# A change to a kernel

A Trainium2 kernel in Tile for eight cores. Each change is traced through the code before it is run; then its result is given, and at the end why.

## The inputs

From the reference program:

~~~python
kernel_name = 'mk_seq_preln_d1_jaxref_r8_8ba3ef'
~~~

The reference program's inputs, by name, type and shape, before any split over the cores:

~~~text
L0_attn_x: bfloat16 [4, 1024, 128]
L0_attn_Wq: bfloat16 [128, 128]
L0_attn_bq: bfloat16 [128]
L0_attn_Wk: bfloat16 [128, 128]
L0_attn_bk: bfloat16 [128]
L0_attn_Wv: bfloat16 [128, 128]
L0_attn_bv: bfloat16 [128]
L0_attn_Wo: bfloat16 [128, 128]
L0_attn_bo: bfloat16 [128]
L0_ffn_Wg: bfloat16 [128, 8]
L0_ffn_Ws1: bfloat16 [128, 256]
L0_ffn_Ws3: bfloat16 [128, 256]
L0_ffn_Ws2: bfloat16 [256, 128]
L0_ffn_We1: bfloat16 [8, 128, 256]
L0_ffn_We3: bfloat16 [8, 128, 256]
L0_ffn_We2: bfloat16 [8, 256, 128]
~~~

## The kernel

This version passes the check below.

~~~python
from contextlib import ExitStack
import ml_dtypes
import numpy as np
from concourse import bass, mybir
BF = mybir.dt.bfloat16
FH = mybir.dt.float16
F32 = mybir.dt.float32
ACT = mybir.ActivationFunctionType
ALU = mybir.AluOpType
ENG = mybir.EngineType
EPS = 1e-5
H, NS = 16, 4
MASKED = -60000.0
SCALE = 1.0 / float(np.sqrt(8.0))
def input_shard_spec():
    return {"L0_attn_x": (("core_a", "core_b"), None, None)}
def kernel(tc, ins, outs):
    nc = tc.nc
    out = outs[0]
    x = ins["L0_attn_x"]
    par = nc.gpsimd.partition_id() & 1
    par_pe = {}
    k = np.arange(128)[:, None]
    i = np.arange(64)[None, :]
    masks = np.stack([np.where(k <= 2 * i + p, 0.0, MASKED) for p in range(2)], 0).astype(np.float16)
    mask_d = nc.inline_tensor(masks, name="causal_masks")
    hm = np.zeros((128, H, 128), np.float16)
    for h in range(H):
        hm[8 * h : 8 * h + 8, h, :] = 1.0
    hm_d = nc.inline_tensor(hm, name="head_masks")
    eyes = np.stack([np.eye(128, dtype=ml_dtypes.bfloat16).view(np.float16), np.eye(128, dtype=np.float16)], 1)
    id_d = nc.inline_tensor(eyes, name="idents_bf_fh")
    sel = np.zeros((8, 8, 128), np.float16)
    for e in range(8):
        sel[e, e, :] = 1.0
    sel_d = nc.inline_tensor(sel, name="expert_sel")
    with ExitStack() as st:
        cp = st.enter_context(tc.sbuf_pool(name="const", bufs=1))
        wk = st.enter_context(tc.sbuf_pool(name="work", bufs=2))
        pp = st.enter_context(tc.sbuf_pool(name="probs", bufs=8))
        sm = st.enter_context(tc.sbuf_pool(name="small", bufs=4))
        ff = st.enter_context(tc.sbuf_pool(name="ffn", bufs=4))
        psS = st.enter_context(tc.psum_pool(name="psS", bufs=2))
        psA = st.enter_context(tc.psum_pool(name="psA", bufs=1))
        fb = st.enter_context(tc.sbuf_pool(name="ffnb", bufs=18))
        tl = st.enter_context(tc.sbuf_pool(name="tail", bufs=10))
        psH = st.enter_context(tc.psum_pool(name="psH", bufs=2))
        x_sb = cp.tile([128, 8, 128], BF, name="x_sb")
        xv = x[0].rearrange("(s p) d -> p s d", p=128)
        idents = cp.tile([128, 2, 128], FH, name="idents")
        ident, idh = idents[:, 0, :].bitcast(BF), idents[:, 1, :]
        wraw = cp.tile([128, 4, 128], BF, name="wraw")
        bqk = cp.tile([128, 2], BF, name="bqk")
        hmask = cp.tile([128, H, 128], FH, name="hmask")
        bvo = cp.tile([128, 2, 128], BF, name="bvo")
        cmask = cp.tile([128, 64], FH, name="cmask")
        xq = cp.tile([128, NS, 128], BF, name="xq")
        wg = cp.tile([128, 8], BF, name="wg")
        esel = cp.tile([8, 8, 128], FH, name="esel")
        w1 = cp.tile([128, 9, 256], BF, name="w1")
        w3 = cp.tile([128, 9, 256], BF, name="w3")
        w2 = cp.tile([128, 9, 2, 128], BF, name="w2")
        def attn_in(nm):
            return ins["L0_attn_" + nm]
        def ffn_in(nm):
            return ins["L0_ffn_" + nm]
        nc.sync.dma_start(out=x_sb[:, 0:2, :], in_=xv[:, 0:2, :])
        nc.scalar.dma_start(out=idents[:], in_=id_d[:, :, :])
        nc.sync.dma_start(out=wraw[:, 0, :], in_=attn_in("Wq")[:, :])
        nc.scalar.dma_start(out=wraw[:, 1, :], in_=attn_in("Wk")[:, :])
        nc.sync.dma_start(out=hmask[:, 0:8, :], in_=hm_d[:, 0:8, :])
        nc.sync.dma_start(out=bqk[:, 0:1], in_=attn_in("bq")[:, None])
        nc.sync.dma_start(out=bqk[:, 1:2], in_=attn_in("bk")[:, None])
        nc.gpsimd.dma_start(out=cmask[:], in_=mask_d[bass.ds(par, 1), :, :].rearrange("o k i -> (o k) i"))
        nc.sync.dma_start(out=x_sb[:, 2:4, :], in_=xv[:, 2:4, :])
        nc.sync.dma_start(out=wraw[:, 2, :], in_=attn_in("Wv")[:, :])
        nc.sync.dma_start(out=bvo[:, 0, :], in_=attn_in("bv")[None, :].to_broadcast([128, 128]))
        nc.sync.dma_start(out=hmask[:, 8:16, :], in_=hm_d[:, 8:16, :])
        nc.sync.dma_start(out=x_sb[:, 4:8, :], in_=xv[:, 4:8, :])
        nc.sync.dma_start(out=wraw[:, 3, :], in_=attn_in("Wo")[:, :])
        nc.sync.dma_start(out=bvo[:, 1, :], in_=attn_in("bo")[None, :].to_broadcast([128, 128]))
        nc.gpsimd.dma_start(
            out=xq[:], in_=x[0].rearrange("(j p t) d -> p j t d", p=128, t=2)[:, :, bass.ds(par, 1), :].rearrange("p j t d -> p j (t d)")
        )
        nc.sync.dma_start(out=wg[:], in_=ffn_in("Wg")[:, :])
        nc.sync.dma_start(out=esel[:], in_=sel_d[:, :, :])
        nc.sync.dma_start(out=w1[:, 8, :], in_=ffn_in("Ws1")[:, :])
        nc.sync.dma_start(out=w3[:, 8, :], in_=ffn_in("Ws3")[:, :])
        nc.sync.dma_start(out=w2[:, 8], in_=ffn_in("Ws2").rearrange("(c f) d -> f c d", f=128))
        nc.sync.dma_start(out=w1[:, 0:8, :], in_=ffn_in("We1").rearrange("e d f -> d e f"))
        nc.sync.dma_start(out=w3[:, 0:8, :], in_=ffn_in("We3").rearrange("e d f -> d e f"))
        for c in range(2):
            nc.sync.dma_start(out=w2[:, 0:8, c, :], in_=ffn_in("We2").rearrange("e (c f) d -> c f e d", f=128)[c])
        nhalf = cp.tile([128, 8], F32, name="nhalf")
        vaug = cp.tile([128, 8, H, 9], BF, name="vaug")
        bqkf = cp.tile([128, 2], F32, name="bqkf")
        idf = cp.tile([128, 128], F32, name="idf")
        wT = cp.tile([128, 3, 128], BF, name="wT")
        woT = cp.tile([128, 128], F32, name="woT")
        epst = cp.tile([128, 1], F32, name="epst")
        xn = cp.tile([128, 8, 128], FH, name="xn")
        xT = cp.tile([128, 8, 128], FH, name="xT")
        kT = cp.tile([128, 8, 128], FH, name="kT")
        qm = [cp.tile([128, H, 128], FH, name=f"qm{j}") for j in range(NS)]
        mv = cp.tile([128, 8, 2], F32, name="mv")
        rstd = cp.tile([128, 8], F32, name="rstd")
        xb = cp.tile([128, NS, 128], F32, name="xb")
        osb = [cp.tile([128, 128], BF, name=f"osb{j}") for j in range(NS)]
        every = [cp.tile([128, 8, 128], BF, name=f"every{j}") for j in range(NS)]
        xTq = xT[:].rearrange("p s t -> p (s t)").rearrange("p (j i t) -> p j i t", j=NS, t=2)
        sched = tc.manual_schedule(engines={ENG.PE, ENG.Activation, ENG.DVE, ENG.Pool})
        st.enter_context(sched)
        qs = {}
        def bn(src, mvt):
            stt = sm.tile([128, 6], F32, name="bnst")
            nc.vector.bn_stats(stt[:], src)
            nc.vector.bn_aggr(mvt, stt[:])
        def p_stats(j):
            stt = sm.tile([128, 2, 6], F32, name="bnst2")
            for n in range(2):
                nc.vector.bn_stats(stt[:, n, :], x_sb[:, 2 * j + n, :])
            for n in range(2):
                nc.vector.bn_aggr(mv[:, 2 * j + n, :], stt[:, n, :])
        def p_rstd_pool(j):
            sl = slice(2 * j, 2 * j + 2)
            ve = sm.tile([128, 2], F32, name="ve")
            nc.vector.tensor_scalar_add(ve[:], mv[:, sl, 1], EPS)
            nc.gpsimd.tensor_tensor(rstd[:, sl], ve[:], nhalf[:, 0:2], ALU.pow)
        def p_xn(j, eng):
            for s in (2 * j, 2 * j + 1):
                eng.tensor_scalar(xn[:, s, :], x_sb[:, s, :], mv[:, s, 0:1], rstd[:, s : s + 1], ALU.subtract, ALU.mult)
        def p_xT_mm(j):
            pt = psH.tile([128, 2, 128], FH, tag="hg", name="pt")
            for s in (2 * j, 2 * j + 1):
                nc.tensor.transpose(pt[:, s - 2 * j, :], xn[:, s, :], idh)
            return pt
        def p_xT_cp(j, pt):
            nc.vector.tensor_copy(xT[:, 2 * j : 2 * j + 2, :], pt[:])
        def p_qk_mm(j):
            pk = psH.tile([128, 512], F32, tag="hg", name="pk")
            nc.tensor.matmul(pk[:, 0:128], wT[:, 0, :], xTq[:, j, :, bass.ds(par_pe[0], 1)], start=True, stop=True)
            nc.tensor.matmul(pk[:, 256:512], wT[:, 1, :], xT[:, 2 * j : 2 * j + 2, :], start=True, stop=True)
            return pk
        def p_qk_cp(j, pk):
            q = wk.tile([128, 128], FH, name="q")
            qs[j] = q
            nc.vector.tensor_scalar_add(q[:], pk[:, 0:128], bqkf[:, 0:1])
            kp = pk[:, 256:512].rearrange("p (s t) -> p s t", s=2)
            kt = kT[:, 2 * j : 2 * j + 2, :]
            if j == 0:
                nc.scalar.activation(kt, kp, ACT.Identity, bias=bqkf[:, 1:2])
            else:
                nc.vector.tensor_scalar_add(kt, kp, bqkf[:, 1:2])
        def p_qm(j, eng, h0, n):
            eng.tensor_tensor(qm[j][:, h0 : h0 + n, :], qs[j][:].unsqueeze(1).to_broadcast([128, n, 128]), hmask[:, h0 : h0 + n, :], ALU.mult)
        def p_v_mm(j):
            pv_ = psH.tile([128, 2, 128], F32, tag="hg", name="pvp")
            for s in (2 * j, 2 * j + 1):
                nc.tensor.matmul(pv_[:, s - 2 * j, :], xT[:, s, :], wT[:, 2, :], start=True, stop=True)
            return pv_
        def p_v_cp(j, pv_):
            for s in (2 * j, 2 * j + 1):
                nc.vector.tensor_tensor(
                    vaug[:, s, :, 0:8],
                    pv_[:, s - 2 * j, :].rearrange("p (h d) -> p h d", h=H),
                    bvo[:, 0, :].rearrange("p (h d) -> p h d", h=H),
                    ALU.add,
                )
        def p_wT_mm(n):
            pw = psH.tile([128, 128], BF, tag="hg", name="pw")
            nc.tensor.transpose(pw[:], wraw[:, n, :], ident)
            return pw
        def p_wT_cp(n, pw):
            nc.vector.tensor_copy(woT[:] if n == 3 else wT[:, n, :], pw[:])
        units = []
        for j in range(NS):
            order = [2 * j, 2 * j + 1] + list(range(2 * j))
            for kb in order:
                if kb == 2 * j + 1:
                    units.append((j, kb, list(range(16)), 64))
                else:
                    units.append((j, kb, list(range(8)), 0))
                    units.append((j, kb, list(range(8, 16)), 0))
        n_u = len(units)
        s_tiles, p_tiles, pv_t = {}, {}, {}
        last_of = {j: max(u for u in range(n_u) if units[u][0] == j) for j in range(NS)}
        pv_left = {j: sum(len(un[2]) for un in units if un[0] == j) for j in range(NS)}
        pv_first = {j: True for j in range(NS)}
        def e_qk(u):
            j, kb, heads, c0 = units[u]
            n = len(heads)
            s = psS.tile([128, 1024], F32, tag="S", name="S")
            s_tiles[u] = s
            for g in range(2):
                hs = heads[g * n // 2 : (g + 1) * n // 2]
                m = kb >= 2 * j
                nc.tensor.matmul(
                    s[:, 512 * g : 512 * (g + 1)], kT[:, kb, :], qm[j][:, hs[0] : hs[-1] + 1, c0:128], start=True, stop=not m
                )
                if m:
                    sv = s[:, 512 * g : 512 * (g + 1)].rearrange("p (h q) -> p h q", h=n // 2)[:, :, 0:64]
                    nc.tensor.matmul(sv, idh, cmask[:].unsqueeze(1).to_broadcast([128, n // 2, 64]), start=False, stop=True)
        def e_exp(u):
            j, kb, heads, c0 = units[u]
            n, w = len(heads), 128 - c0
            p = pp.tile([128, n, w], BF, tag="P", name="P")
            p_tiles[u] = p
            nc.scalar.activation(p[:], s_tiles.pop(u)[:].rearrange("p (h q) -> p h q", h=n), ACT.Exp, scale=SCALE)
        def e_pv(u):
            j, kb, heads, c0 = units[u]
            if j not in pv_t:
                pv_t[j] = psA.tile([128, H, 9], F32, tag="pv", name="pv")
            p = p_tiles.pop(u)
            for a, h in enumerate(heads):
                pv_left[j] -= 1
                nc.tensor.matmul(
                    pv_t[j][c0:128, h, :], p[:, a, :], vaug[:, kb, h, :], start=pv_first[j], stop=pv_left[j] == 0, skip_group_check=True
                )
                pv_first[j] = False
        x1s, x2Ts, ys = {}, {}, {}
        def misc(shape, dt, name):
            return psA.tile(shape, dt, tag="misc", name=name)
        attn = {}
        def normalise(j):
            pv = pv_t[j]
            rl = sm.tile([128, H], F32, name="rl")
            a = wk.tile([128, H, 8], F32, name="a")
            attn[j] = a
            return [
                lambda: nc.vector.reciprocal(rl[:], pv[:, :, 8]),
                lambda: nc.vector.tensor_tensor(a[:], pv[:, :, 0:8], rl[:].unsqueeze(2).to_broadcast([128, H, 8]), ALU.mult),
            ]
        def g_post(j):
            a = attn[j]
            yield []
            pt = misc([128, 128], F32, "pat")
            nc.tensor.transpose(pt[:], a[:].rearrange("p h d -> p (h d)"), idf[:])
            yield None
            aT = wk.tile([128, 128], F32, name="aT")
            yield [lambda: nc.vector.tensor_copy(aT[:], pt[:])]
            po = misc([128, 128], F32, "po")
            nc.tensor.matmul(po[:], aT[:], woT[:], start=True, stop=True)
            yield None
            x1 = wk.tile([128, 128], F32, name="x1")
            x1s[j] = x1
            mv2 = sm.tile([128, 2], F32, name="mv2")
            stt = sm.tile([128, 6], F32, name="bnst")
            ve = sm.tile([128, 1], F32, name="ve2")
            yield [
                lambda: nc.vector.tensor_tensor(x1[:], po[:], xb[:, j, :], ALU.add),
                lambda: nc.vector.bn_stats(stt[:], x1[:]),
                lambda: nc.vector.bn_aggr(mv2[:], stt[:]),
                lambda: nc.vector.tensor_scalar_add(ve[:], mv2[:, 1:2], EPS),
            ]
            r2 = sm.tile([128, 1], F32, name="r2")
            nc.gpsimd.tensor_tensor(r2[:], ve[:], nhalf[:, 0:1], ALU.pow)
            yield None
            xn2 = wk.tile([128, 128], FH, name="xn2")
            yield [lambda: nc.vector.tensor_scalar(xn2[:], x1[:], mv2[:, 0:1], r2[:], ALU.subtract, ALU.mult)]
            pt2 = misc([128, 128], FH, "pt2")
            nc.tensor.transpose(pt2[:], xn2[:], idh)
            yield None
            x2T = wk.tile([128, 9, 128], FH, name="x2T")
            x2Ts[j] = x2T
            yield [lambda: nc.vector.tensor_copy(x2T[:, 8, :], pt2[:])]
            pg = misc([128, 8], F32, "pg")
            pgs[j] = pg
            nc.tensor.matmul(pg[:], x2T[:, 8, :], wg[:], start=True, stop=True)
            yield None
        pgs, ths = {}, {}
        def e_gate(j):
            ths[j] = sm.tile([128, 8], F32, name="th")
            nc.scalar.activation(ths[j][:], pgs.pop(j)[:], ACT.Tanh, scale=0.5)
        def topk(th):
            g = sm.tile([128, 8], F32, name="g")
            m8 = sm.tile([128, 8], F32, name="m8")
            den = sm.tile([128, 1], F32, name="den")
            rest = sm.tile([128, 8], F32, name="rest")
            rden = sm.tile([128, 1], F32, name="rden")
            seln = sm.tile([128, 8], F32, name="seln")
            wgt = sm.tile([128, 8], FH, name="wgt")
            return wgt, [
                lambda: nc.vector.tensor_scalar(g[:], th[:], 0.5, 0.5, ALU.mult, ALU.add),
                lambda: nc.vector.max(m8[:], g[:]),
                lambda: nc.vector.memset(m8[:, 2:8], -1.0),
                lambda: nc.vector.tensor_tensor(den[:], m8[:, 0:1], m8[:, 1:2], ALU.add),
                lambda: nc.vector.match_replace(rest[:], m8[:], g[:], 0.0),
                lambda: nc.vector.reciprocal(rden[:], den[:]),
                lambda: nc.vector.tensor_tensor(seln[:], g[:], rest[:], ALU.subtract),
                lambda: nc.vector.tensor_scalar(wgt[:], seln[:], rden[:], None, ALU.mult),
            ]
        def g_route(j):
            wgt, ops = topk(ths[j])
            yield ops
            pwt = misc([8, 128], FH, "pwt")
            nc.tensor.transpose(pwt[:], wgt[:], idh)
            yield None
            wgT = sm.tile([8, 128], FH, name="wgT")
            yield [lambda: nc.vector.tensor_copy(wgT[:], pwt[:])]
            x2T = x2Ts[j]
            for c in range(2):
                pb = misc([128, 4, 128], F32, "pb")
                for e in range(4):
                    nc.tensor.matmul(pb[:, e, :], esel[:, 4 * c + e, :], wgT[:], start=True, stop=True)
                yield None
                yield [
                    lambda pb=pb, c=c: nc.vector.tensor_tensor(
                        x2T[:, 4 * c : 4 * c + 4, :], pb[:], x2T[:, 8, :].unsqueeze(1).to_broadcast([128, 4, 128]), ALU.mult
                    )
                ]
                todo.extend((j, e) for e in range(4 * c, 4 * c + 4))
            yield None
        def run(gen):
            for r in gen:
                for op in r or ():
                    op()
        def mm_h(o, j, e):
            for f in range(2):
                nc.tensor.matmul(o[:, f, :], w1[:, e, 128 * f : 128 * f + 128], x2Ts[j][:, 8, :], start=True, stop=True)
        def mm_g(o, j, e):
            for f in range(2):
                nc.tensor.matmul(o[:, f, :], w3[:, e, 128 * f : 128 * f + 128], x2Ts[j][:, e, :], start=True, stop=True)
        def mm_y(j, b, e, first, last):
            for f in range(2):
                nc.tensor.matmul(ys[j][:], b[:, f, :], w2[:, e, f, :], start=first and f == 0, stop=last and f == 1)
        ORDER = (8, 0, 1, 2, 3, 4, 5, 6, 7)
        prods = {}
        y_done = []
        def f_mm(j, e):
            hg = psH.tile([128, 2, 2, 128], F32, tag="hg", name="hg")
            mm_h(hg[:, 0], j, e)
            mm_g(hg[:, 1], j, e)
            return hg
        def f_tanh(hg):
            t = ff.tile([128, 2, 128], BF, name="t")
            nc.scalar.activation(t[:], hg[:, 0], ACT.Tanh, scale=0.5)
            return t
        def f_prod(j, e, hg, t):
            a = ff.tile([128, 2, 128], BF, name="fa")
            b = fb.tile([128, 2, 128], BF, name="fb")
            prods[j, e] = b[:]
            return [
                lambda: nc.vector.scalar_tensor_tensor(a[:], t[:], 1.0, hg[:, 0], ALU.add, ALU.mult),
                lambda: nc.vector.tensor_tensor(b[:], a[:], hg[:, 1], ALU.mult),
            ]
        def y_part(last):
            return (8, 0, 1, 2, 3) if last == 3 else (4, 5, 6, 7)
        def y_begin(j, last):
            ys[j] = misc([128, 128], F32, "y")
            es = y_part(last)
            for e in es:
                mm_y(j, prods[j, e], e, e == es[0], e == es[-1])
        def y_end(j, last):
            nxt = osb[j] if last == 7 else wk.tile([128, 128], F32, name="x1y")
            nc.vector.scalar_tensor_tensor(nxt[:], ys[j][:], 1.0 / 6.0, x1s[j][:], ALU.mult, ALU.add)
            x1s[j] = nxt
            y_done.append((j, last))
        def e_out(j, k):
            nc.vector.scalar_tensor_tensor(osb[j][:], ys[j][:], k, x1s[j][:], ALU.mult, ALU.add)
        def wide_h(s, j, es):
            for n, e in enumerate(es):
                mm_h(s[:, n], j, e)
        def wide_g(s, j, es):
            for n, e in enumerate(es):
                mm_g(s[:, n], j, e)
        def wide_silu(h, es):
            a = tl.tile([128, len(es), 2, 128], BF, tag="tsilu", name="tsilu")
            nc.scalar.activation(a[:], h[:, 0 : len(es)], ACT.Silu)
            return a
        def wide_prod(a, g, j, es, k):
            b = tl.tile([128, len(es), 2, 128], BF, tag="tprod", name="tprod")
            nc.vector.scalar_tensor_tensor(b[:], a[:], k, g[:, 0 : len(es)], ALU.mult, ALU.mult)
            for n, e in enumerate(es):
                prods[j, e] = b[:, n]
        def wide_tile():
            s = psS.tile([128, 2, 2, 2, 128], F32, tag="S", name="S")
            return s[:, 0], s[:, 1]
        def tail(j, jp, left):
            jobs = [left[n : n + 2] for n in range(0, len(left), 2)]
            for op in normalise(j):
                op()
            post = g_post(j)
            def stage():
                for op in next(post):
                    op()
                next(post)
            def job(es):
                h, g = wide_tile()
                wide_h(h, jp, es)
                wide_g(g, jp, es)
                return es, g, wide_silu(h, es)
            def job_end(es, g, a):
                wide_prod(a, g, jp, es, 2.0)
            stage()
            live = [job(es) for es in jobs[:2]]
            stage()
            stage()
            for jb in live:
                job_end(*jb)
            live = [job(es) for es in jobs[2:4]]
            stage()
            for jb in live[:1]:
                job_end(*jb)
            stage()
            for jb in live[1:]:
                job_end(*jb)
            assert len(jobs) <= 4 and left[-1] == 7
            rest = [e for e in ORDER if e in (4, 5, 6, 7) or (jp, 3) not in y_done]
            e_gate(j)
            hg = psH.tile([128, 2, 1, 2, 128], F32, tag="hg", name="hg8")
            mm_h(hg[:, 0, 0], j, 8)
            mm_g(hg[:, 1, 0], j, 8)
            pairs = [[0, 1], [2, 3], [4, 5], [6, 7]]
            silu = [None] * 4
            h_t, g_t = [None] * 4, [None] * 4
            a8 = wide_silu(hg[:, 0], [8])
            for n in range(2):
                h_t[n], g_t[n] = wide_tile()
                wide_h(h_t[n], j, pairs[n])
                silu[n] = wide_silu(h_t[n], pairs[n])
            route = g_route(j)
            for op in next(route):
                op()
            next(route)
            ys[jp] = psA.tile([128, 128], F32, tag="pv", name="y_prev")
            for e in rest:
                mm_y(jp, prods[jp, e], e, e == rest[0], e == 7)
            wide_prod(a8, hg[:, 1], j, [8], 1.0)
            run(route)
            e_out(jp, 1.0 / 6.0)
            send(jp)
            h_t[2] = psA.tile([128, 2, 2, 128], F32, tag="pv", name="h45")[:]
            wide_h(h_t[2], j, pairs[2])
            silu[2] = wide_silu(h_t[2], pairs[2])
            ys[j] = misc([128, 128], F32, "y")
            mm_y(j, prods[j, 8], 8, True, False)
            for n in range(4):
                if n == 2:
                    g_t[2] = psH.tile([128, 2, 2, 128], F32, tag="hg", name="g45")[:]
                wide_g(g_t[n], j, pairs[n])
                wide_prod(silu[n], g_t[n], j, pairs[n], 1.0)
                if n == 0:
                    h_t[3], g_t[3] = wide_tile()
                    wide_h(h_t[3], j, pairs[3])
                    silu[3] = wide_silu(h_t[3], pairs[3])
                if n > 0:
                    for e in pairs[n - 1]:
                        mm_y(j, prods[j, e], e, False, False)
            for e in pairs[3]:
                mm_y(j, prods[j, e], e, False, e == 7)
            e_out(j, 1.0 / 3.0)
        ov = out.rearrange("b (j p t) d -> j p b t d", j=NS, t=2)
        def send(j):
            inc = cc.remote_dma_broadcast_einops(every[j][:], osb[j][:], remote_sem=cc.sems[j], repeat="R p f -> S p R f")
            cc.wait_inc(cc.sems[j], inc, acquire=[every[j][:]])
            nc.sync.dma_start(out=ov[j], in_=every[j][:].rearrange("p (b t) d -> p b t d", t=2))
        cc = st.enter_context(tc.collective(replica_groups=[list(range(8))], shared_outs=[e[:] for e in every], sems=NS))
        warm = cp.tile([128, 512], FH, name="warm")
        nc.vector.memset(warm[:], 0.0)
        nc.vector.memset(epst[:], EPS)
        nc.gpsimd.memset(nhalf[:], -0.5)
        nc.gpsimd.memset(vaug[:, :, :, 8:9], 1.0)
        nc.gpsimd.tensor_copy(idf[:], ident)
        wps = psA.tile([128, 512], F32, tag="misc", name="wps")
        def warm_up(n, w=512):
            for _ in range(n):
                nc.tensor.matmul(wps[:, 0:w], warm[:, 0:128], warm[:, 0:w], start=True, stop=True)
        warm_up(4)
        par_pe[0] = nc.tensor.partition_id() & 1
        warm_up(1)
        p_stats(0)
        sd = sm.tile([128, 2], F32, name="sd")
        nc.scalar.activation(sd[:], mv[:, 0:2, 1], ACT.Sqrt, bias=epst[:])
        nc.vector.reciprocal(rstd[:, 0:2], sd[:])
        pw = psH.tile([128, 2, 128], BF, tag="hg", name="pwqk")
        for n in range(2):
            nc.tensor.transpose(pw[:, n, :], wraw[:, n, :], ident)
            warm_up(3, 128)
        nc.scalar.copy(wT[:, 0:2, :], pw[:])
        nc.scalar.preload_act_table(ACT.Exp)
        p_xn(0, nc.vector)
        pt = p_xT_mm(0)
        warm_up(4, 128)
        p_xT_cp(0, pt)
        p_stats(1)
        p_rstd_pool(1)
        nc.vector.tensor_copy(bqkf[:], bqk[:])
        pk = p_qk_mm(0)
        warm_up(4)
        p_qk_cp(0, pk)
        p_qm(0, nc.vector, 0, 4)
        p_qm(0, nc.vector, 4, 4)
        e_qk(0)
        p_qm(0, nc.vector, 8, 8)
        p_xn(1, nc.vector)
        e_qk(1)
        pw = p_wT_mm(2)
        pt = p_xT_mm(1)
        p_wT_cp(2, pw)
        p_xT_cp(1, pt)
        pk = p_qk_mm(1)
        pvp = p_v_mm(0)
        p_qk_cp(1, pk)
        p_qm(1, nc.vector, 0, 4)
        p_qm(1, nc.vector, 4, 4)
        p_v_cp(0, pvp)
        def g_prologue():
            p_stats(2)
            p_rstd_pool(2)
            yield [lambda: p_qm(1, nc.vector, 8, 8)]
            pw = p_wT_mm(3)
            yield None
            yield [lambda: p_wT_cp(3, pw), lambda: p_xn(2, nc.vector)]
            pvp = p_v_mm(1)
            nc.gpsimd.tensor_tensor(xb[:], xq[:], bvo[:, 1, :].unsqueeze(1).to_broadcast([128, NS, 128]), ALU.add)
            yield None
            yield [lambda: p_v_cp(1, pvp)]
            pt = p_xT_mm(2)
            yield None
            yield [lambda: p_xT_cp(2, pt), lambda: p_stats(3), lambda: p_rstd_pool(3)]
            pk = p_qk_mm(2)
            yield None
            yield [lambda: p_qk_cp(2, pk)]
            p_qm(2, nc.gpsimd, 0, 4)
            pvp = p_v_mm(2)
            yield None
            p_qm(2, nc.gpsimd, 4, 4)
            yield [lambda: p_v_cp(2, pvp), lambda: p_xn(3, nc.vector)]
            pt = p_xT_mm(3)
            yield None
            p_qm(2, nc.gpsimd, 8, 4)
            yield [lambda: p_xT_cp(3, pt)]
            pk = p_qk_mm(3)
            yield None
            p_qm(2, nc.gpsimd, 12, 4)
            yield [lambda: p_qk_cp(3, pk)]
            pvp = p_v_mm(3)
            yield None
            yield [lambda: p_v_cp(3, pvp)]
            for g in range(0, H, 4):
                p_qm(3, nc.gpsimd, g, 4)
                yield None
                yield []
            yield None
        todo = []
        def g_slot_post(j):
            yield from g_post(j)
            todo.append((j, 8))
            yield from g_route(j)
        def resume(queue):
            while queue:
                r = next(queue[0], "end")
                if r != "end":
                    return r
                queue.pop(0)
            return None
        def weave(streams):
            streams = [list(x) for x in streams if x]
            while streams:
                for x in streams:
                    x.pop(0)()
                streams = [x for x in streams if x]
        pros, posts = [g_prologue()], []
        pend_pv, flight, cooked, y_jobs, y_live, phase = [], [], [], [], None, "dve"
        for u in range(n_u):
            e_exp(u)
            ready = cooked
            cooked = [(j, e, hg, f_tanh(hg)) for j, e, hg in flight]
            for j in list(pgs):
                e_gate(j)
            if 2 <= u + 1 < n_u:
                e_qk(u + 1)
            fresh = any(w >= 0 and units[w][0] != units[u][0] for w in (u - 1, u - 2))
            pend_pv.append((u + (2 if fresh or u < 8 else 1), u))
            streams = []
            for dl, v in sorted(pend_pv):
                if dl <= u:
                    e_pv(v)
                    pend_pv.remove((dl, v))
                    if pv_left[units[v][0]] == 0 and units[v][0] < NS - 1:
                        streams.append(normalise(units[v][0]))
                        posts.append(g_slot_post(units[v][0]))
            if y_live:
                streams.append([lambda: y_end(*y_live)])
            if phase == "dve" and posts:
                streams.append(resume(posts))
                phase = "pe" if posts else "dve"
            done = []
            for j, e, hg, t in ready:
                streams.append(f_prod(j, e, hg, t))
                if e in (3, 7):
                    done.append((j, e))
            streams.append(resume(pros))
            weave(streams)
            if y_live and y_live[1] == 7:
                send(y_live[0])
            y_live = None
            if y_jobs:
                y_live = y_jobs.pop(0)
                y_begin(*y_live)
            elif phase == "pe":
                resume(posts)
                phase = "dve"
            resume(pros)
            y_jobs.extend(done)
            flight = []
            if todo and u < n_u - 2:
                j, e = todo.pop(0)
                flight.append((j, e, f_mm(j, e)))
        nc.scalar.preload_act_table_set("silu_and_others")
        for dl, v in sorted(pend_pv):
            e_pv(v)
        assert not flight
        for j, e, hg, t in cooked:
            for op in f_prod(j, e, hg, t):
                op()
        if y_live:
            y_end(*y_live)
        assert not posts and all(j == NS - 2 for j, e in todo), (len(posts), y_jobs, todo)
        tail(NS - 1, NS - 2, [e for j, e in todo])
        send(NS - 1)
~~~

## The check

Each version is built for the chip and then run in the instruction-level simulator with its race detector on. The run must end, and the outputs must be finite and agree with the reference within bounds. A version can fail by a data race, a semaphore race, a deadlock, NaN or inf, wrong values, a read of memory that it has not written, or a refusal by the build. The simulator fills memory that was never written with NaN and refuses most reads of bytes that still belong to an earlier tile. Tile gives a tile its slot at its first write; tiles of one tag take their slots in the order in which the code first writes them, while other ready work may be reordered; a deadlock over slots is found when the kernel is built.

## Change 1, to the kernel above

~~~diff
--- before.py
+++ after.py
@@ -147,7 +147,7 @@
             nc.vector.tensor_scalar_add(q[:], pk[:, 0:128], bqkf[:, 0:1])
             kp = pk[:, 256:512].rearrange("p (s t) -> p s t", s=2)
             kt = kT[:, 2 * j : 2 * j + 2, :]
-            if j == 0:
+            if j < 2:
                 nc.scalar.activation(kt, kp, ACT.Identity, bias=bqkf[:, 1:2])
             else:
                 nc.vector.tensor_scalar_add(kt, kp, bqkf[:, 1:2])
@@ -232,12 +232,12 @@
             ]
         def g_post(j):
             a = attn[j]
-            yield []
-            pt = misc([128, 128], F32, "pat")
-            nc.tensor.transpose(pt[:], a[:].rearrange("p h d -> p (h d)"), idf[:])
-            yield None
             aT = wk.tile([128, 128], F32, name="aT")
-            yield [lambda: nc.vector.tensor_copy(aT[:], pt[:])]
+            pt = []
+            def tr_a():
+                pt.append(misc([128, 128], F32, "pat"))
+                nc.tensor.transpose(pt[0][:], a[:].rearrange("p h d -> p (h d)"), idf[:])
+            yield [tr_a, lambda: nc.vector.tensor_copy(aT[:], pt[0][:])]
             po = misc([128, 128], F32, "po")
             nc.tensor.matmul(po[:], aT[:], woT[:], start=True, stop=True)
             yield None
@@ -256,13 +256,17 @@
             nc.gpsimd.tensor_tensor(r2[:], ve[:], nhalf[:, 0:1], ALU.pow)
             yield None
             xn2 = wk.tile([128, 128], FH, name="xn2")
-            yield [lambda: nc.vector.tensor_scalar(xn2[:], x1[:], mv2[:, 0:1], r2[:], ALU.subtract, ALU.mult)]
-            pt2 = misc([128, 128], FH, "pt2")
-            nc.tensor.transpose(pt2[:], xn2[:], idh)
-            yield None
             x2T = wk.tile([128, 9, 128], FH, name="x2T")
             x2Ts[j] = x2T
-            yield [lambda: nc.vector.tensor_copy(x2T[:, 8, :], pt2[:])]
+            pt2 = []
+            def tr_x():
+                pt2.append(misc([128, 128], FH, "pt2"))
+                nc.tensor.transpose(pt2[0][:], xn2[:], idh)
+            yield [
+                lambda: nc.vector.tensor_scalar(xn2[:], x1[:], mv2[:, 0:1], r2[:], ALU.subtract, ALU.mult),
+                tr_x,
+                lambda: nc.vector.tensor_copy(x2T[:, 8, :], pt2[0][:]),
+            ]
             pg = misc([128, 8], F32, "pg")
             pgs[j] = pg
             nc.tensor.matmul(pg[:], x2T[:, 8, :], wg[:], start=True, stop=True)
@@ -271,14 +275,14 @@
         def e_gate(j):
             ths[j] = sm.tile([128, 8], F32, name="th")
             nc.scalar.activation(ths[j][:], pgs.pop(j)[:], ACT.Tanh, scale=0.5)
-        def topk(th):
+        def topk(th, dt):
             g = sm.tile([128, 8], F32, name="g")
             m8 = sm.tile([128, 8], F32, name="m8")
             den = sm.tile([128, 1], F32, name="den")
             rest = sm.tile([128, 8], F32, name="rest")
             rden = sm.tile([128, 1], F32, name="rden")
             seln = sm.tile([128, 8], F32, name="seln")
-            wgt = sm.tile([128, 8], FH, name="wgt")
+            wgt = sm.tile([128, 8], dt, name="wgt")
             return wgt, [
                 lambda: nc.vector.tensor_scalar(g[:], th[:], 0.5, 0.5, ALU.mult, ALU.add),
                 lambda: nc.vector.max(m8[:], g[:]),
@@ -290,8 +294,10 @@
                 lambda: nc.vector.tensor_scalar(wgt[:], seln[:], rden[:], None, ALU.mult),
             ]
         def g_route(j):
-            wgt, ops = topk(ths[j])
-            yield ops
+            wgt, ops = topk(ths[j], FH)
+            yield ops[:4]
+            yield None
+            yield ops[4:]
             pwt = misc([8, 128], FH, "pwt")
             nc.tensor.transpose(pwt[:], wgt[:], idh)
             yield None
@@ -377,6 +383,8 @@
             return s[:, 0], s[:, 1]
         def tail(j, jp, left):
             jobs = [left[n : n + 2] for n in range(0, len(left), 2)]
+            assert len(jobs) <= 4 and left[-1] == 7
+            live, rest = [], [e for e in ORDER if e in (4, 5, 6, 7) or (jp, 3) not in y_done]
             for op in normalise(j):
                 op()
             post = g_post(j)
@@ -384,71 +392,97 @@
                 for op in next(post):
                     op()
                 next(post)
-            def job(es):
-                h, g = wide_tile()
-                wide_h(h, jp, es)
-                wide_g(g, jp, es)
-                return es, g, wide_silu(h, es)
-            def job_end(es, g, a):
-                wide_prod(a, g, jp, es, 2.0)
+            def job():
+                if jobs:
+                    es = jobs.pop(0)
+                    h, g = wide_tile()
+                    wide_h(h, jp, es)
+                    wide_g(g, jp, es)
+                    live.append((es, g, wide_silu(h, es)))
+            def job_end():
+                if live:
+                    es, g, a = live.pop(0)
+                    wide_prod(a, g, jp, es, 2.0)
             stage()
-            live = [job(es) for es in jobs[:2]]
+            job()
+            job()
             stage()
+            job_end()
+            job()
             stage()
-            for jb in live:
-                job_end(*jb)
-            live = [job(es) for es in jobs[2:4]]
-            stage()
-            for jb in live[:1]:
-                job_end(*jb)
-            stage()
-            for jb in live[1:]:
-                job_end(*jb)
-            assert len(jobs) <= 4 and left[-1] == 7
-            rest = [e for e in ORDER if e in (4, 5, 6, 7) or (jp, 3) not in y_done]
+            job_end()
             e_gate(j)
-            hg = psH.tile([128, 2, 1, 2, 128], F32, tag="hg", name="hg8")
-            mm_h(hg[:, 0, 0], j, 8)
-            mm_g(hg[:, 1, 0], j, 8)
-            pairs = [[0, 1], [2, 3], [4, 5], [6, 7]]
-            silu = [None] * 4
-            h_t, g_t = [None] * 4, [None] * 4
-            a8 = wide_silu(hg[:, 0], [8])
-            for n in range(2):
-                h_t[n], g_t[n] = wide_tile()
-                wide_h(h_t[n], j, pairs[n])
-                silu[n] = wide_silu(h_t[n], pairs[n])
-            route = g_route(j)
-            for op in next(route):
+            h_t, g_t, silu = {}, {}, {}
+            def e_h(es, h, g):
+                h_t[es], g_t[es] = h, g
+                wide_h(h, j, es)
+                silu[es] = wide_silu(h, es)
+            def e_g(es):
+                for n, e in enumerate(es):
+                    for f in range(2):
+                        nc.tensor.matmul(
+                            g_t[es][:, n, f, :], w3[:, e, 128 * f : 128 * f + 128], x2Ts[j][:, 8, :], start=True, stop=True
+                        )
+            P = ((0, 1), (2, 3), (4, 5), (6, 7))
+            e_h(P[0], *wide_tile())
+            e_g(P[0])
+            job_end()
+            job()
+            wgt, ops = topk(ths[j], F32)
+            for op in ops:
                 op()
-            next(route)
-            ys[jp] = psA.tile([128, 128], F32, tag="pv", name="y_prev")
+            if jobs or len(live):
+                job_end()
+            e_h(P[1], *wide_tile())
+            e_g(P[1])
+            e_h(P[2], *[psH.tile([128, 2, 2, 128], F32, tag="hg", name="hg45")[:] for _ in range(2)])
+            e_g(P[2])
+            ys[jp] = misc([128, 128], F32, "y_prev")
             for e in rest:
                 mm_y(jp, prods[jp, e], e, e == rest[0], e == 7)
-            wide_prod(a8, hg[:, 1], j, [8], 1.0)
-            run(route)
+            wide_prod(silu[P[0]], g_t[P[0]], j, P[0], 1.0)
+            Y, scaled = {}, {}
+            def e_Y(es, tag):
+                Y[es] = psA.tile([128, 2, 128], F32, tag=tag, name="Y")
+                for n, e in enumerate(es):
+                    for f in range(2):
+                        nc.tensor.matmul(Y[es][:, n, :], prods[j, e][:, f, :], w2[:, e, f, :], start=f == 0, stop=f == 1)
+            def e_scale(es):
+                for n, e in enumerate(es):
+                    scaled[e] = wk.tile([128, 128], FH, name=f"scaled{e}")
+                    nc.scalar.activation(scaled[e][:], Y[es][:, n, :], ACT.Identity, scale=wgt[:, e : e + 1])
+            e_h(P[3], *wide_tile())
+            e_g(P[3])
+            e_Y(P[0], "pv")
             e_out(jp, 1.0 / 6.0)
             send(jp)
-            h_t[2] = psA.tile([128, 2, 2, 128], F32, tag="pv", name="h45")[:]
-            wide_h(h_t[2], j, pairs[2])
-            silu[2] = wide_silu(h_t[2], pairs[2])
-            ys[j] = misc([128, 128], F32, "y")
-            mm_y(j, prods[j, 8], 8, True, False)
-            for n in range(4):
-                if n == 2:
-                    g_t[2] = psH.tile([128, 2, 2, 128], F32, tag="hg", name="g45")[:]
-                wide_g(g_t[n], j, pairs[n])
-                wide_prod(silu[n], g_t[n], j, pairs[n], 1.0)
-                if n == 0:
-                    h_t[3], g_t[3] = wide_tile()
-                    wide_h(h_t[3], j, pairs[3])
-                    silu[3] = wide_silu(h_t[3], pairs[3])
-                if n > 0:
-                    for e in pairs[n - 1]:
-                        mm_y(j, prods[j, e], e, False, False)
-            for e in pairs[3]:
-                mm_y(j, prods[j, e], e, False, e == 7)
-            e_out(j, 1.0 / 3.0)
+            wide_prod(silu[P[1]], g_t[P[1]], j, P[1], 1.0)
+            e_scale(P[0])
+            y3 = psS.tile([128, 2, 2, 2, 128], F32, tag="S", name="y3")
+            ys[j] = y3[:, 0, 0, 0, :]
+            def e_acc(es):
+                for e in es:
+                    nc.tensor.matmul(ys[j][:], idh, scaled[e][:], start=e == 0, stop=False)
+            e_Y(P[1], "misc")
+            wide_prod(silu[P[2]], g_t[P[2]], j, P[2], 1.0)
+            hg8 = psH.tile([128, 2, 1, 2, 128], F32, tag="hg", name="hg8")
+            e_h((8,), hg8[:, 0], hg8[:, 1])
+            e_g((8,))
+            e_acc(P[0])
+            e_scale(P[1])
+            wide_prod(silu[P[3]], g_t[P[3]], j, P[3], 1.0)
+            e_Y(P[2], "pv")
+            e_acc(P[1])
+            e_scale(P[2])
+            wide_prod(silu[(8,)], g_t[(8,)], j, (8,), 1.0)
+            e_Y(P[3], "misc")
+            e_acc(P[2])
+            e_scale(P[3])
+            for f in range(2):
+                nc.tensor.matmul(ys[j][:], prods[j, 8][:, f, :], w2[:, 8, f, :], start=False, stop=False)
+            for e in P[3]:
+                nc.tensor.matmul(ys[j][:], idh, scaled[e][:], start=False, stop=e == 7)
+            nc.vector.scalar_tensor_tensor(osb[j][:], ys[j][:], 1.0 / 3.0, x1s[j][:], ALU.mult, ALU.add)
         ov = out.rearrange("b (j p t) d -> j p b t d", j=NS, t=2)
         def send(j):
             inc = cc.remote_dma_broadcast_einops(every[j][:], osb[j][:], remote_sem=cc.sems[j], repeat="R p f -> S p R f")
@@ -491,53 +525,62 @@
         p_qm(0, nc.vector, 0, 4)
         p_qm(0, nc.vector, 4, 4)
         e_qk(0)
+        p_xn(1, nc.vector)
+        pt = p_xT_mm(1)
         p_qm(0, nc.vector, 8, 8)
-        p_xn(1, nc.vector)
         e_qk(1)
-        pw = p_wT_mm(2)
-        pt = p_xT_mm(1)
-        p_wT_cp(2, pw)
         p_xT_cp(1, pt)
         pk = p_qk_mm(1)
-        pvp = p_v_mm(0)
+        e_exp(0)
+        e_exp(1)
         p_qk_cp(1, pk)
+        e_qk(2)
+        pw = p_wT_mm(2)
         p_qm(1, nc.vector, 0, 4)
         p_qm(1, nc.vector, 4, 4)
-        p_v_cp(0, pvp)
+        p_wT_cp(2, pw)
         def g_prologue():
-            p_stats(2)
-            p_rstd_pool(2)
-            yield [lambda: p_qm(1, nc.vector, 8, 8)]
+            yield [lambda: p_stats(2), lambda: p_rstd_pool(2)]
+            pvp0 = p_v_mm(0)
+            yield None
+            yield [lambda: p_qm(1, nc.vector, 8, 8), lambda: p_xn(2, nc.vector)]
             pw = p_wT_mm(3)
             yield None
-            yield [lambda: p_wT_cp(3, pw), lambda: p_xn(2, nc.vector)]
-            pvp = p_v_mm(1)
             nc.gpsimd.tensor_tensor(xb[:], xq[:], bvo[:, 1, :].unsqueeze(1).to_broadcast([128, NS, 128]), ALU.add)
-            yield None
-            yield [lambda: p_v_cp(1, pvp)]
-            pt = p_xT_mm(2)
-            yield None
-            yield [lambda: p_xT_cp(2, pt), lambda: p_stats(3), lambda: p_rstd_pool(3)]
-            pk = p_qk_mm(2)
-            yield None
-            yield [lambda: p_qk_cp(2, pk)]
+            yield [lambda: p_v_cp(0, pvp0), lambda: p_wT_cp(3, pw)]
+            pvp1 = p_v_mm(1)
+            pt2 = p_xT_mm(2)
+            yield None
+            yield [lambda: p_xT_cp(2, pt2), lambda: p_v_cp(1, pvp1)]
+            pk2 = p_qk_mm(2)
+            yield None
+            yield [lambda: p_qk_cp(2, pk2), lambda: p_stats(3), lambda: p_rstd_pool(3)]
+            pvp2 = p_v_mm(2)
+            yield None
             p_qm(2, nc.gpsimd, 0, 4)
-            pvp = p_v_mm(2)
+            yield [lambda: p_v_cp(2, pvp2)]
             yield None
             p_qm(2, nc.gpsimd, 4, 4)
-            yield [lambda: p_v_cp(2, pvp), lambda: p_xn(3, nc.vector)]
-            pt = p_xT_mm(3)
+            yield [lambda: p_xn(3, nc.vector)]
             yield None
             p_qm(2, nc.gpsimd, 8, 4)
-            yield [lambda: p_xT_cp(3, pt)]
-            pk = p_qk_mm(3)
+            yield []
+            pt3 = p_xT_mm(3)
             yield None
             p_qm(2, nc.gpsimd, 12, 4)
-            yield [lambda: p_qk_cp(3, pk)]
-            pvp = p_v_mm(3)
-            yield None
-            yield [lambda: p_v_cp(3, pvp)]
-            for g in range(0, H, 4):
+            yield [lambda: p_xT_cp(3, pt3)]
+            yield None
+            yield []
+            pk3 = p_qk_mm(3)
+            yield None
+            yield [lambda: p_qk_cp(3, pk3)]
+            yield None
+            p_qm(3, nc.gpsimd, 0, 4)
+            yield []
+            pvp3 = p_v_mm(3)
+            yield None
+            yield [lambda: p_v_cp(3, pvp3)]
+            for g in range(4, H, 4):
                 p_qm(3, nc.gpsimd, g, 4)
                 yield None
                 yield []
@@ -561,31 +604,34 @@
                     x.pop(0)()
                 streams = [x for x in streams if x]
         pros, posts = [g_prologue()], []
-        pend_pv, flight, cooked, y_jobs, y_live, phase = [], [], [], [], None, "dve"
+        pend_pv, flight, cooked, y_jobs, y_live, phase, fin = [], [], [], [], None, "dve", []
         for u in range(n_u):
-            e_exp(u)
+            if u > 1:
+                e_exp(u)
             ready = cooked
             cooked = [(j, e, hg, f_tanh(hg)) for j, e, hg in flight]
             for j in list(pgs):
                 e_gate(j)
-            if 2 <= u + 1 < n_u:
+            if 3 <= u + 1 < n_u:
                 e_qk(u + 1)
             fresh = any(w >= 0 and units[w][0] != units[u][0] for w in (u - 1, u - 2))
-            pend_pv.append((u + (2 if fresh or u < 8 else 1), u))
-            streams = []
+            pend_pv.append((u + (3 if fresh else 2 if u < 8 else 1), u))
+            streams = [normalise(j) for j in fin]
+            posts.extend(g_slot_post(j) for j in fin)
+            fin = []
             for dl, v in sorted(pend_pv):
                 if dl <= u:
                     e_pv(v)
                     pend_pv.remove((dl, v))
                     if pv_left[units[v][0]] == 0 and units[v][0] < NS - 1:
-                        streams.append(normalise(units[v][0]))
-                        posts.append(g_slot_post(units[v][0]))
+                        fin.append(units[v][0])
             if y_live:
                 streams.append([lambda: y_end(*y_live)])
             if phase == "dve" and posts:
                 streams.append(resume(posts))
                 phase = "pe" if posts else "dve"
             done = []
+            streams = [[f for x in streams if x for f in x]]
             for j, e, hg, t in ready:
                 streams.append(f_prod(j, e, hg, t))
                 if e in (3, 7):
~~~

### Trace

1. Hunks in order.
- `p_qk_cp`: kT for j=1 moves to ScalarE.
- `g_post`: both transposes become closures; psA tag "misc", three stages left.
- `topk`/`g_route`: wgt dtype becomes a parameter, and the ops are split 4 + 4.
- `tail`: jobs rearranged; new hg45, Y, `scaled{e}` and y3 tiles; the gate weight is applied after w2.
- Prologue: `e_exp(0)`, `e_exp(1)` and `e_qk(2)` move before the loop. `p_v_mm(0)`, `p_v_cp(0)` leave it for `g_prologue`.
- Loop: exp from u=2, `e_qk` from u+1=3, a fresh delay of 3, normalise deferred through `fin`, streams flattened.

2. PSUM space. psS takes 2 x 4 KiB (4 banks), psH 2 banks, psA misc and pv 2 banks, so 8 in all. Y is 1 KiB, hg45 2 KiB, hg8 2 KiB, and y3 has the S shape. No bank is added. `scaled{e}` adds 8 tags x 2 x 256 B = 4 KiB of SBUF; the large constants and pools stay far below 208 KiB.

3. Prologue S slots. `e_qk(0)` and `e_qk(1)` fill both. `e_exp(0)` and `e_exp(1)` read them, and `e_qk(2)` follows both. All of qm0 is written before `e_qk(1)`. At u=2 come `e_exp(2)` and `e_qk(3)`; no unit is skipped or repeated.

4. Prologue psH slots: pwqk, pt0, pk0, pt1, pk1, pw2. pt1 reuses a slot already read by the wT copy. pw2 comes after `p_qk_cp(1, pk)`. No cycle here.

5. `g_prologue` by hand. Each trip resumes once before `weave` (its list runs inside it) and once after.
- u=0: list stats2, rstd2; after it `p_v_mm(0)`.
- u=1: list qm1 heads 8-15 and xn2; after it `p_wT_mm(3)`.
- u=2: list `p_v_cp(0, pvp0)`, `p_wT_cp(3, pw)`; after it v_mm(1), xT_mm(2).
- u=3: xT_cp2, v_cp1. u=4: qk_cp2. u=8: xT_cp3. u=10: qk_cp3. u=12: v_cp3.

`e_qk(4)` at u=3 needs qm1 heads 8-15, written at u=1. The `p_qm(2, ...)` calls begin at u=5, after qs[2] exists.

6. Does every `e_pv` follow the vaug write it reads? The due time is `u + (3 if fresh else 2 if u < 8 else 1)`. For u=0 both w are negative, so fresh is False and the due time is 2. At u=2 the loop `for dl, v in sorted(pend_pv)` calls `e_pv(0)`, reading `vaug[:, kb, h, :]` with kb=0, heads 0-7. That loop stands above `streams.append(resume(pros))` and above `weave(streams)`. The vaug[:, 0, :, 0:8] write is emitted only in that later weave.

7. Could another line write those bytes first? The writers of vaug are the memset of `vaug[:, :, :, 8:9]` (column 8 only) and `p_v_cp`. The prologue's `p_v_cp(0, pvp)` is deleted with no replacement. `p_v_mm(0)` at u=0 fills only PSUM. So columns 0-7 of block 0 have no earlier writer. The later copy becomes a write after a read, and the matmul is not made to wait for it. Since PE follows a manual schedule, the matmul stays where it was written.

8. Are other blocks late as well? `e_pv(1)` is due at 3, after the copy. `e_pv(3)` (fresh, due 6) reads block 2, written at u=3. Block 4 is due at 13 and written at u=5; block 6 is due at 24 and written at u=12. Only the very first call is early, by part of one trip.

9. pv slot, one buffer. j=0 finishes at u=4, is normalised at u=5, and j=1 first writes at 6. j=1 finishes at 10, normalised at 11, next write 13. j=2 finishes at 21, normalised at 22, next write 24. The delay of 3 keeps this order. At u=13 unit 12 precedes unit 11: the start on unit 10 cleared the bank over four quadrants, so unit 12 sets bits in quadrants 2-3, and unit 11 adds there and overwrites in 0-1, as the Trainium skill's PSUM page describes for has_written.

10. psH in the loop. (0,8) is issued at u=8 and consumed at u=10; pk3 is issued at u=9 and read at 10. Experts 0-3 are queued at u=11, so there is no third live tile at u=9. After that two hg tiles are alive, and each new one follows the `f_prod` that frees a slot.

11. Tail slots. S goes job, job, job, P0, possibly a fourth job, P1, P3, y3, each emitted after the `wide_prod` that frees a slot. misc goes pg, y_prev, Y(P1), Y(P3), and pv goes Y(P0), Y(P2), each after its reader (`e_out` or `e_scale`). hg8 follows P2's product. Every ScalarE scale precedes the PE accumulation that needs it. No cycle appears.

12. Tail arithmetic. The weight is per token and linear in the product. Y has tokens on partitions, so the [128,1] scale `wgt[:, e : e + 1]` fits. Expert 8 stays unscaled. The accumulation starts at e=0 and stops at e=7.

13. Weighing. The build seems to find slots for all tiles. The one certain fault is step 6: the first PV matmul reads vaug block 0, columns 0-7, before anything has written them, on every schedule. NaN would spread from there into pv and the output, but the first event is the read of never-written memory. The forecast is a failure by that read, with NaN as the other way it could be reported.

Verdict before the run: it reads memory that it has not written, or goes out of bounds (chance of passing: 4 in 100).

### Result

The version read memory that it had not written, or went out of bounds.

~~~text
concourse.bass_interp.WorkerFailure: Worker process crashed during simulation: 1 (exit code 1), 2 (exit code 1), 3 (exit code 1), 4 (exit code 1), 5 (exit code 1), 6 (exit code 1), 7 (exit code 1), 8 (exit code 1)
Worker 1 raised RuntimeError: Attempt to read data for sbuf tensor vaug_165 (id: 20) accessed memory that's partially uninitialized
(The other workers' errors are in this exception's `raised`, and on stderr.)
~~~

## Trying a fix

Step 6 of the trace found this fault. The tensor vaug_165 in the message is the tile `vaug`. "Partially uninitialized" fits step 7: only column 8 is set. The cure makes unit 0 due at u=3, one trip after `p_v_cp(0, pvp0)`, and leaves the new prologue alone.

~~~diff
--- before.py
+++ after.py
@@ -616,5 +616,5 @@
                 e_qk(u + 1)
             fresh = any(w >= 0 and units[w][0] != units[u][0] for w in (u - 1, u - 2))
-            pend_pv.append((u + (3 if fresh else 2 if u < 8 else 1), u))
+            pend_pv.append((u + (3 if fresh or u == 0 else 2 if u < 8 else 1), u))
             streams = [normalise(j) for j in fin]
             posts.extend(g_slot_post(j) for j in fin)
~~~

Units 0 and 1 both fall due at u=3 and sort in that order, after the weave at u=2 that writes vaug blocks 0 and 1. Four P tiles are alive then, of 8. Unit 2 stays at u=4, so `fin` and the pv slot order do not move. The remaining risk is a second fault in the rewritten tail, where a recount of the slots finds no cycle. Chance of passing: 87 in 100.

The patched version passed the check.

The pass bears out that the read at u=2 stood ahead of its writer in the same trip, and the check found no second fault behind it; the patched version was not run on a chip. The patch cures the fault. It gives up the earlier place of unit 0's PV matmuls and holds their P tile one trip longer. The other place to mend is `g_prologue`: `p_v_cp(0, pvp0)` could stand in its second list, woven at u=1, since `p_v_mm(0)` is emitted at the end of u=0.

## Why change 1 failed

The deciding rule is how Tile tracks dependencies, from the history of accesses to a tile: they follow emission order, so no wait helps a reader traced before its writer. Before the change `p_v_cp(0, pvp)` stood ahead of the loop, so the same due trip for unit 0 was safe. A chip would be harmed too: the matmul would take leftover SBUF bytes as V for block 0.

The trace in hindsight. The forecast before the first run was right, and steps 6 and 7 decided it. Step 4 is false in "pt1 reuses a slot already read by the wT copy": with two slots taken in turn, pwqk's slot goes to pk0, and pt1 takes that of pt0, which `p_xT_cp(0, pt)` read; its conclusion stands. Step 11 names too few readers: the first two S jobs reuse slots read by `e_exp`, not by a `wide_prod`, `y_prev` follows `e_gate`'s read of pg, and Y(P0) follows `normalise`'s read of pv; its order stands. Step 10 is false in its last sentence for one expert: the tile of (0,1) at u=12 takes pvp3's slot, which `p_v_cp(3, pvp3)` read; it does not wait for an `f_prod`, and the slots still suffice. The recounts of steps 5, 8 and 9 hold for the failing version. The patched version's pass settles, for the simulator only, the doubts over tail values in steps 9 to 12; those over slots were settled when the failing version was built. NaN as the reported form, left open in step 13, did not occur.

To carry over. When a producer moves from straight-line code into a generator resumed inside a loop, number the trip and the place within the trip of its write, and compare them with the earliest due trip of each consumer. If the producer is emitted only inside the weave, a consumer emitted above the weave needs it woven on an earlier trip.
